# A change to a kernel

A Trainium2 kernel in Tile for eight cores. Each change is traced through the code before it is run; then its result is given, and at the end why.

## The reference

~~~python
import numpy as np
import jax
import jax.numpy as jnp
def _softmax(x, axis=-1):
    return jax.nn.softmax(x, axis=axis)
def _gelu(x):
    return jax.nn.gelu(x, approximate=True)
def _silu(x):
    return jax.nn.silu(x)
def _sigmoid(x):
    return jax.nn.sigmoid(x)
def _layernorm(x, axis=-1, eps=1e-05):
    m = jnp.mean(x, axis=axis, keepdims=True)
    v = jnp.var(x, axis=axis, keepdims=True)
    return (x - m) / jnp.sqrt(v + eps)
def _scatter_add(tgt, idx, src, axis=0):
    return tgt.at[idx].add(src)
def _segment_sum(src, seg, n):
    return jax.ops.segment_sum(src, seg, n)
kernel_name = 'mk_flamingo_gated_d1_seqx_r8_10fcb5'
def setup_float32(seed: int=0):
    np.random.seed(seed)
    _w = jnp.asarray
    def _rec_inputs():
        import jax
        import jax.numpy as jnp
        _rk = jax.random.key(0)
        x = -0.0002928 + 1 * jax.random.normal(jax.random.fold_in(_rk, 1), (16, 128, 128), jnp.float32)
        _lenS = 128 - jax.random.randint(jax.random.fold_in(_rk, 7), (16,), 0, max(1, 128 // 4) + 1, jnp.int32)
        _lenS2 = 128 - jax.random.randint(jax.random.fold_in(_rk, 8), (16,), 0, max(1, 128 // 4) + 1, jnp.int32)
        _ctx_1024P = jax.random.normal(jax.random.fold_in(_rk, 11), (16, 16, 128), jnp.float32)
        _ctx_1024c = jax.random.dirichlet(jax.random.fold_in(_rk, 511), 0.3 * jnp.ones((16,), jnp.float32), (16, 128))
        _ctx_1024t = jnp.einsum('bsk,bkd->bsd', _ctx_1024c, _ctx_1024P)
        _ctx_1024t = _ctx_1024t * jax.lax.rsqrt(jnp.mean(jnp.square(_ctx_1024t)) + 1e-12) * 0.953939
        ctx_1024 = -1.39393e-06 + 0.999914 * (_ctx_1024t + 0.3 * jax.random.normal(jax.random.fold_in(_rk, 611), (16, 128, 128), jnp.float32))
        _g = jax.random.normal(jax.random.fold_in(_rk, 9001), (2, 1), jnp.float32)
        _g = jnp.sign(_g) * jnp.maximum(jnp.abs(_g), 1.0) + (_g == 0) * 1.0
        g_xattn = _g[0]
        g_ffn = _g[1]
        return (x, ctx_1024, g_xattn, g_ffn)
    x, ctx_1024, g_xattn, g_ffn = _rec_inputs()
    def _L0_xattn_setup():
        import jax, jax.numpy as jnp
        import numpy as np
        B, T, D, H = (2, 256, 128, 16)
        DH = D // H
        key = jax.random.key(0)
        ks = jax.random.split(key, 11)
        s = 1.0 / np.sqrt(D)
        return {'q': jax.random.normal(ks[0], (B, T, D), jnp.float32), 'k': jax.random.normal(ks[1], (B, T, D), jnp.float32), 'v': jax.random.normal(ks[2], (B, T, D), jnp.float32), 'wq_w': jax.random.normal(ks[3], (D, D), jnp.float32) * s, 'wq_b': jnp.zeros((D,), jnp.float32), 'wk_w': jax.random.normal(ks[4], (D, D), jnp.float32) * s, 'wk_b': jnp.zeros((D,), jnp.float32), 'wv_w': jax.random.normal(ks[5], (D, D), jnp.float32) * s, 'wv_b': jnp.zeros((D,), jnp.float32), 'wo_w': jax.random.normal(ks[6], (D, D), jnp.float32) * s, 'wo_b': jnp.zeros((D,), jnp.float32)}
    _L0_xattn_all = _L0_xattn_setup()
    _L0_xattn_in = {k: v for k, v in _L0_xattn_all.items() if k in ('wq_w', 'wq_b', 'wk_w', 'wk_b', 'wv_w', 'wv_b', 'wo_w', 'wo_b')}
    del _L0_xattn_all
    def _L0_ffn_setup():
        import jax, jax.numpy as jnp
        import numpy as np
        B, S, D, H, E = (4, 256, 128, 512, 8)
        key = jax.random.key(0)
        ks = jax.random.split(key, 8)
        s_d = 1.0 / np.sqrt(D)
        s_h = 1.0 / np.sqrt(H)
        return {'x': jax.random.normal(ks[0], (B, S, D), dtype=jnp.float32), 'gate_w': jax.random.uniform(ks[1], (E, D), jnp.float32, -s_d, s_d), 'gate_b': jax.random.uniform(ks[2], (E,), jnp.float32, -s_d, s_d), 'w1': jax.random.uniform(ks[3], (E, H, D), jnp.float32, -s_d, s_d), 'b1': jax.random.uniform(ks[4], (E, H), jnp.float32, -s_d, s_d), 'w2': jax.random.uniform(ks[5], (E, D, H), jnp.float32, -s_h, s_h), 'b2': jax.random.uniform(ks[6], (E, D), jnp.float32, -s_h, s_h)}
    _L0_ffn_all = _L0_ffn_setup()
    _L0_ffn_in = {k: v for k, v in _L0_ffn_all.items() if k in ('gate_w', 'gate_b', 'w1', 'b1', 'w2', 'b2')}
    del _L0_ffn_all
    return {'x': x, 'ctx_1024': ctx_1024, 'g_xattn': g_xattn, 'g_ffn': g_ffn, 'L0_xattn_wq_w': _L0_xattn_in['wq_w'], 'L0_xattn_wq_b': _L0_xattn_in['wq_b'], 'L0_xattn_wk_w': _L0_xattn_in['wk_w'], 'L0_xattn_wk_b': _L0_xattn_in['wk_b'], 'L0_xattn_wv_w': _L0_xattn_in['wv_w'], 'L0_xattn_wv_b': _L0_xattn_in['wv_b'], 'L0_xattn_wo_w': _L0_xattn_in['wo_w'], 'L0_xattn_wo_b': _L0_xattn_in['wo_b'], 'L0_ffn_gate_w': _L0_ffn_in['gate_w'], 'L0_ffn_gate_b': _L0_ffn_in['gate_b'], 'L0_ffn_w1': _L0_ffn_in['w1'], 'L0_ffn_b1': _L0_ffn_in['b1'], 'L0_ffn_w2': _L0_ffn_in['w2'], 'L0_ffn_b2': _L0_ffn_in['b2']}
def reference_float32(x, ctx_1024, g_xattn, g_ffn, L0_xattn_wq_w, L0_xattn_wq_b, L0_xattn_wk_w, L0_xattn_wk_b, L0_xattn_wv_w, L0_xattn_wv_b, L0_xattn_wo_w, L0_xattn_wo_b, L0_ffn_gate_w, L0_ffn_gate_b, L0_ffn_w1, L0_ffn_b1, L0_ffn_w2, L0_ffn_b2):
    import jax
    import jax.numpy as jnp
    def _L0_xattn_ref(q, k, v, wq_w, wq_b, wk_w, wk_b, wv_w, wv_b, wo_w, wo_b):
        import jax, jax.numpy as jnp
        import numpy as np
        B, T, D, H = (2, 256, 128, 16)
        DH = D // H
        b, t, d = q.shape
        wq = (q @ wq_w.T + wq_b).reshape(b, t, H, DH)
        wk = (k @ wk_w.T + wk_b).reshape(b, t, H, DH)
        wv = (v @ wv_w.T + wv_b).reshape(b, t, H, DH)
        scores = jnp.einsum('bthd,bshd->bhts', wq, wk) / jnp.sqrt(jnp.float32(DH))
        probs = jax.nn.softmax(scores, axis=-1)
        attn = jnp.einsum('bhts,bshd->bthd', probs, wv)
        attn = attn.reshape(b, t, d)
        return attn @ wo_w.T + wo_b
    def _L0_ffn_ref(x, gate_w, gate_b, w1, b1, w2, b2):
        import jax, jax.numpy as jnp
        import numpy as np
        B, S, D, H, E = (4, 256, 128, 512, 8)
        b, s, d = x.shape
        xf = x.reshape(-1, d)
        logits = xf @ gate_w.T + gate_b
        top1 = jnp.argmax(logits, axis=-1)
        out = jnp.zeros_like(xf)
        n_experts = w1.shape[0]
        for e in range(n_experts):
            h = jax.nn.relu(xf @ w1[e].T + b1[e])
            y = h @ w2[e].T + b2[e]
            out = out + jnp.where((top1 == e)[:, None], y, jnp.zeros((), y.dtype))
        return out.reshape(b, s, d)
    x = x + jnp.tanh(g_xattn[0]) * _L0_xattn_ref(_layernorm(x, axis=-1), ctx_1024, ctx_1024, L0_xattn_wq_w, L0_xattn_wq_b, L0_xattn_wk_w, L0_xattn_wk_b, L0_xattn_wv_w, L0_xattn_wv_b, L0_xattn_wo_w, L0_xattn_wo_b)
    x = x + jnp.tanh(g_ffn[0]) * _L0_ffn_ref(_layernorm(x, axis=-1), L0_ffn_gate_w, L0_ffn_gate_b, L0_ffn_w1, L0_ffn_b1, L0_ffn_w2, L0_ffn_b2)
    return x
_drawn_inputs = setup_float32
def setup_float32(seed=0):
    import zlib
    import numpy as np
    out = dict(_drawn_inputs(seed))
    spreads = {'L0_xattn_wq_b': (0.0, 0.1),
     'L0_xattn_wk_b': (0.0, 0.8),
     'L0_xattn_wv_b': (0.0, 0.1),
     'L0_xattn_wo_b': (0.0, 0.1)}
    factors = {'L0_ffn_b1': 3.234}
    for name, (base, spread) in spreads.items():
        noise = np.random.default_rng([zlib.crc32(name.encode()), seed]).standard_normal(out[name].shape)
        drawn = base * np.exp(spread * noise) if base else spread * noise
        out[name] = jnp.asarray(drawn.astype(out[name].dtype))
    for name, factor in factors.items():
        out[name] = (out[name] * factor).astype(out[name].dtype)
    return out
def setup_inputs():
    return {k: jnp.asarray(v).astype(jnp.bfloat16) for k, v in setup_float32(0).items()}
def reference(**inputs):
    out = reference_float32(**{k: v.astype(jnp.float32) for k, v in inputs.items()})
    return jax.tree.map(lambda v: v.astype(jnp.bfloat16), out)
~~~

## The kernel

This version passes the check below. Lines that stand in the diff are not repeated here, as marked.

~~~python
import numpy as np
import concourse.bass as bass
import concourse.tile as tile
from concourse import mybir
from concourse.masks import make_identity
BF = mybir.dt.bfloat16
F32 = mybir.dt.float32
U32 = mybir.dt.uint32
ACT = mybir.ActivationFunctionType
OP = mybir.AluOpType
AX = mybir.AxisListType
GROUPS = [list(range(8))]
CORES = ("core_a", "core_b", "hbm")
EPS = 1e-5
def input_shard_spec():
    return {
        "x": (CORES, None, None),
        "ctx_1024": (CORES, None, None),
        "L0_ffn_w1": (CORES, None, None),
        "L0_ffn_w2": (CORES, None, None),
    }
def kernel(tc, ins, outs):
    nc = tc.nc
    ins = {k: v[:] for k, v in ins.items()}
    x, ctx = ins["x"], ins["ctx_1024"]
    out = outs[0][:]
    with (
        tc.sbuf_pool(name="const", bufs=1) as cp,
        tc.sbuf_pool(name="work", bufs=1) as wp,
# ... lines 30 to 40 stand in the diff
        wo_sb = wp.tile([128, 128], BF, name="wo_sb")
        w1_sb = wp.tile([128, 4, 128], BF, name="w1_sb")
        w2_sb = wp.tile([128, 512], BF, name="w2_sb")
        bq_r = cp.tile([1, 128], BF, name="bq_r")
        bk_r = cp.tile([1, 128], BF, name="bk_r")
        bv_r = cp.tile([1, 128], BF, name="bv_r")
        bo_r = cp.tile([1, 128], BF, name="bo_r")
# ... lines 48 to 102 stand in the diff
            nc.vector.tensor_scalar(out=e[:], in0=e[:], scalar1=1.0, scalar2=None, op0=OP.add)
            r = cp.tile([128, 1], F32, name="tr" + nm)
# ... lines 105 to 194 stand in the diff
        gsum = cp.tile([8, 1], F32, name="gsum")
        nc.vector.tensor_reduce(out=gsum[:], in_=gate_sb[:], axis=AX.X, op=OP.add)
        gmean = cp.tile([8, 1], F32, name="gmean")
        nc.vector.tensor_scalar(out=gmean[:], in0=gsum[:], scalar1=1.0 / 128, scalar2=None, op0=OP.mult)
        gc = cp.tile([8, 128], F32, name="gc")
        nc.vector.tensor_scalar(out=gc[:], in0=gate_sb[:], scalar1=gmean[:], scalar2=None, op0=OP.subtract)
# ... lines 201 to 321 stand in the diff
~~~

## The check

Each version is built for the chip and then run in the instruction-level simulator with its race detector on. The run must end, and the outputs must be finite and agree with the reference within bounds. A version can fail by a data race, a semaphore race, a deadlock, NaN or inf, wrong values, a read of memory that it has not written, or a refusal by the build. The simulator fills memory that was never written with NaN and refuses most reads of bytes that still belong to an earlier tile. Tile gives a tile its slot at its first write; tiles of one tag take their slots in the order in which the code first writes them, while other ready work may be reordered; a deadlock over slots is found when the kernel is built.

## Change 1, to the kernel above

~~~diff
--- before.py
+++ after.py
@@ -30,11 +30,11 @@
         tc.psum_pool(name="ps", bufs=1) as pp,
     ):
         nbank = [0]
-        def bank(shape, dt=F32, tag="ps", bufs=8, name=None):
+        def bank(shape, dt=F32, tag="m", bufs=2, name=None):
             nbank[0] += 1
             return pp.tile(shape, dt, tag=tag, bufs=bufs, name=name or f"b{nbank[0]}")
+        x_sb = wp.tile([128, 2, 128], BF, name="x_sb")
         ctx_sb = wp.tile([128, 2, 128], BF, name="ctx_sb")
-        x_sb = wp.tile([128, 2, 128], BF, name="x_sb")
         wk_sb = wp.tile([128, 128], BF, name="wk_sb")
         wq_sb = wp.tile([128, 128], BF, name="wq_sb")
         wv_sb = wp.tile([128, 128], BF, name="wv_sb")
@@ -48,55 +48,53 @@
         bo_c = cp.tile([128, 1], BF, name="bo_c")
         gate_sb = cp.tile([8, 128], BF, name="gate_sb")
         gb_r = cp.tile([128, 8], BF, name="gb_r")
-        b1_sb = cp.tile([8, 512], BF, name="b1_sb")
-        b2_sb = cp.tile([8, 128], BF, name="b2_sb")
+        b1_sb = cp.tile([128, 512], BF, name="b1_sb")
+        b2_sb = cp.tile([128, 128], BF, name="b2_sb")
         gx_b = cp.tile([128, 1], BF, name="gx_b")
         gf_b = cp.tile([128, 1], BF, name="gf_b")
         nc.sync.dma_start(out=x_sb[:], in_=x.rearrange("b t d -> t b d"))
         nc.scalar.dma_start(out=ctx_sb[:], in_=ctx.rearrange("b t d -> t b d"))
         nc.sync.dma_start(out=wq_sb[:], in_=ins["L0_xattn_wq_w"])
         nc.scalar.dma_start(out=wk_sb[:], in_=ins["L0_xattn_wk_w"])
-        nc.sync.dma_start(out=w1_sb[:], in_=ins["L0_ffn_w1"].rearrange("e (c h) d -> h (e c) d", c=4))
-        nc.gpsimd.dma_start(out=w2_sb[:], in_=ins["L0_ffn_w2"].rearrange("e d h -> d (e h)"))
         nc.scalar.dma_start(out=wv_sb[:], in_=ins["L0_xattn_wv_w"])
+        nc.scalar.preload_act_table_set("natural_log_exp_and_others")
+        ident = cp.tile([128, 128], BF, name="ident")
+        make_identity(nc, ident[:])
         nc.sync.dma_start(out=bq_r[:], in_=ins["L0_xattn_wq_b"].unsqueeze(0))
         nc.sync.dma_start(out=bk_r[:], in_=ins["L0_xattn_wk_b"].unsqueeze(0))
+        nc.sync.dma_start(out=w1_sb[:], in_=ins["L0_ffn_w1"].rearrange("e (c h) d -> h (e c) d", c=4))
+        nc.gpsimd.dma_start(out=gx_b[:], in_=ins["g_xattn"].unsqueeze(0).broadcast_to([128, 1]))
+        nc.gpsimd.dma_start(out=gate_sb[:], in_=ins["L0_ffn_gate_w"])
+        nc.sync.dma_start(out=w2_sb[:], in_=ins["L0_ffn_w2"].rearrange("e d h -> d (e h)"))
+        nc.sync.dma_start(out=wo_sb[:], in_=ins["L0_xattn_wo_w"])
         nc.sync.dma_start(out=bv_r[:], in_=ins["L0_xattn_wv_b"].unsqueeze(0))
-        nc.sync.dma_start(out=wo_sb[:], in_=ins["L0_xattn_wo_w"])
-        nc.gpsimd.dma_start(out=gate_sb[:], in_=ins["L0_ffn_gate_w"])
-        nc.gpsimd.dma_start(out=gx_b[:], in_=ins["g_xattn"].unsqueeze(0).broadcast_to([128, 1]))
+        nc.sync.dma_start(out=bo_r[:], in_=ins["L0_xattn_wo_b"].unsqueeze(0))
+        nc.gpsimd.dma_start(out=bo_c[:], in_=ins["L0_xattn_wo_b"].unsqueeze(1))
+        nc.gpsimd.dma_start(out=gb_r[:], in_=ins["L0_ffn_gate_b"].unsqueeze(0).broadcast_to([128, 8]))
         nc.gpsimd.dma_start(out=gf_b[:], in_=ins["g_ffn"].unsqueeze(0).broadcast_to([128, 1]))
-        nc.sync.dma_start(out=bo_r[:], in_=ins["L0_xattn_wo_b"].unsqueeze(0))
-        nc.sync.dma_start(out=bo_c[:], in_=ins["L0_xattn_wo_b"].unsqueeze(1))
-        nc.gpsimd.dma_start(out=gb_r[:], in_=ins["L0_ffn_gate_b"].unsqueeze(0).broadcast_to([128, 8]))
-        nc.sync.dma_start(out=b1_sb[:], in_=ins["L0_ffn_b1"])
-        nc.sync.dma_start(out=b2_sb[:], in_=ins["L0_ffn_b2"])
-        ident = cp.tile([128, 128], BF, name="ident")
-        make_identity(nc, ident[:])
+        nc.gpsimd.memset(b1_sb[:], 0.0)
+        nc.gpsimd.memset(b2_sb[:], 0.0)
+        nc.sync.dma_start(out=b1_sb[0:8, :], in_=ins["L0_ffn_b1"])
+        nc.sync.dma_start(out=b2_sb[0:8, :], in_=ins["L0_ffn_b2"])
         ones_r = cp.tile([1, 256], BF, name="ones_r")
         nc.vector.memset(ones_r[:], 1.0)
-        ones_s = cp.tile([128, 32], BF, name="ones_s")
-        nc.vector.memset(ones_s[:], 1.0)
-        mpad = cp.tile([128, 2, 4, 32], BF, name="mpad")
-        nc.vector.memset(mpad[:], 0.0)
+        eps_t = cp.tile([128, 1], F32, name="eps_t")
+        nc.vector.memset(eps_t[:], EPS)
+        mk = [cp.tile([128, 128], BF, name=f"mk{b}") for b in range(2)]
+        for b in range(2):
+            nc.vector.memset(mk[b][:], 0.0)
+        v = wp.tile([128, 2, 16, 9], BF, name="v")
+        nc.vector.memset(v[:, :, :, 8:9], 1.0)
         mask4 = cp.tile([128, 4], F32, name="mask4")
         nc.vector.tensor_reduce(
             out=mask4[:], in_=ident[:].rearrange("p (g j d) -> p j g d", g=4, j=4),
             axis=AX.XY, op=OP.add)
-        sel4 = cp.tile([128, 4], F32, name="sel4")
-        nc.vector.tensor_reduce(
-            out=sel4[:], in_=ident[:].rearrange("p (g r) -> p r g", g=4)[:, 0:4, :],
-            axis=AX.X, op=OP.add)
-        sel = cp.tile([128, 4, 128], BF, name="sel")
-        nc.gpsimd.tensor_copy(out=sel[:], in_=sel4[:].unsqueeze(2).broadcast_to([128, 4, 128]))
         eid = cp.tile([128, 8, 128], BF, name="eid")
         for e in range(8):
-            nc.gpsimd.tensor_scalar(out=eid[:, e, :], in0=ident[:], scalar1=float(e + 1), scalar2=None, op0=OP.mult)
+            nc.gpsimd.tensor_scalar(out=eid[:, e, :], in0=ident[:], scalar1=float(e + 1), scalar2=-1.0, op0=OP.mult, op1=OP.add)
         iota8 = cp.tile([128, 8], F32, name="iota8")
-        nc.gpsimd.iota(iota8[:], pattern=[[1, 8]], base=1, channel_multiplier=0,
+        nc.gpsimd.iota(iota8[:], pattern=[[1, 8]], base=0, channel_multiplier=0,
                        allow_small_or_imprecise_dtypes=True)
-        eps_t = cp.tile([128, 1], F32, name="eps_t")
-        nc.vector.memset(eps_t[:], EPS)
         def tanh_of(g, nm):
             e = cp.tile([128, 1], F32, name="te" + nm)
             nc.scalar.activation(out=e[:], in_=g, func=ACT.Exp, scale=2.0)
@@ -105,90 +103,106 @@
             nc.vector.reciprocal(out=r[:], in_=e[:])
             nc.vector.tensor_scalar(out=r[:], in0=r[:], scalar1=-2.0, scalar2=1.0, op0=OP.mult, op1=OP.add)
             return r
-        tgx = tanh_of(gx_b[:], "x")
-        tgf = tanh_of(gf_b[:], "f")
+        def transposed(src, dst, eng):
+            t = bank([128, 128], BF, tag="m")
+            nc.tensor.transpose(t[:], src, ident[:])
+            if eng is nc.scalar:
+                nc.scalar.copy(out=dst, in_=t[:])
+            else:
+                eng.tensor_copy(out=dst, in_=t[:])
+        def ln_stats(src, nm):
+            st = wp.tile([128, 6], F32, name="st" + nm)
+            mv = wp.tile([128, 2], F32, name="mv" + nm)
+            rs = wp.tile([128, 1], F32, name="rs" + nm)
+            ln = wp.tile([128, 1], F32, name="ln" + nm)
+            nc.vector.bn_stats(out=st[:], in_=src)
+            nc.vector.bn_aggr(out=mv[:], in_=st[:])
+            nc.scalar.activation(out=ln[:], in_=mv[:, 1:2], func=ACT.Ln, bias=eps_t[:])
+            nc.scalar.activation(out=rs[:], in_=ln[:], func=ACT.Exp, scale=-0.5)
+            return mv, rs
+        def ln_apply(src, dst, mv, rs):
+            nc.vector.tensor_scalar(out=dst, in0=src, scalar1=mv[:, 0:1], scalar2=rs[:], op0=OP.subtract, op1=OP.mult)
+        ctxT = wp.tile([128, 256], BF, name="ctxT")
+        xT = wp.tile([128, 256], BF, name="xT")
+        xn = wp.tile([128, 2, 128], BF, name="xn")
+        xnT = [wp.tile([128, 128], BF, name=f"xnT{b}") for b in range(2)]
+        wkT = wp.tile([128, 128], BF, name="wkT")
+        wqT = wp.tile([128, 128], BF, name="wqT")
+        wvT = wp.tile([128, 128], BF, name="wvT")
+        kT = wp.tile([128, 2, 128], BF, name="kT")
+        qm = [wp.tile([128, 4, 128], BF, name=f"qm{b}") for b in range(2)]
+        stats = [ln_stats(x_sb[:, b, :], f"1{b}") for b in range(2)]
+        t = bank([128, 2, 128], BF, tag="m")
+        for b in range(2):
+            nc.tensor.transpose(t[:, b, :], ctx_sb[:, b, :], ident[:])
+        nc.scalar.copy(out=ctxT[:], in_=t[:].rearrange("p b t -> p (b t)"))
+        transposed(wq_sb[:], wqT[:], nc.vector)
+        transposed(wk_sb[:], wkT[:], nc.scalar)
+        for b in range(2):
+            ln_apply(x_sb[:, b, :], xn[:, b, :], *stats[b])
+        for b in range(2):
+            transposed(xn[:, b, :], xnT[b][:], nc.vector)
+        kps = bank([128, 256], tag="m")
+        nc.tensor.matmul(kps[:], lhsT=bk_r[:], rhs=ones_r[:], start=True, stop=False)
+        nc.tensor.matmul(kps[:], lhsT=wkT[:], rhs=ctxT[:], start=False, stop=True)
+        nc.scalar.copy(out=kT[:].rearrange("p b t -> p (b t)"), in_=kps[:])
+        for b in range(2):
+            qps = bank([128, 128], tag="m")
+            nc.tensor.matmul(qps[:], lhsT=bq_r[:], rhs=ones_r[:, 0:128], start=True, stop=False)
+            nc.tensor.matmul(qps[:], lhsT=wqT[:], rhs=xnT[b][:], start=False, stop=True)
+            for j in range(4):
+                if j < 2:
+                    nc.vector.tensor_scalar(out=qm[b][:, j, :], in0=qps[:], scalar1=mask4[:, j:j + 1], scalar2=None, op0=OP.mult)
+                else:
+                    nc.scalar.activation(out=qm[b][:, j, :], in_=qps[:], func=ACT.Copy, scale=mask4[:, j:j + 1])
+        scale = 1.0 / float(np.sqrt(8.0))
+        pT = [[wp.tile([128, 512], BF, name=f"pT{b}{g}") for g in range(4)] for b in range(2)]
+        def scores(b):
+            for g in range(4):
+                r = slice(32 * g, 32 * g + 32)
+                s = bank([128, 4, 128], tag="s", bufs=2)
+                for j in range(4):
+                    nc.tensor.matmul(s[:, j, :], lhsT=qm[b][r, j, :], rhs=kT[r, b, :], start=True, stop=True)
+                nm = wp.tile([128, 4], BF, name=f"nm{b}{g}")
+                nc.vector.tensor_reduce(out=nm[:], in_=s[:], axis=AX.X, op=OP.max, negate=True)
+                st = bank([128, 512], tag="st", bufs=2)
+                nc.tensor.matmul(st[:], lhsT=kT[r, b, :], rhs=qm[b][r].rearrange("p j t -> p (j t)"), start=True, stop=False)
+                for j in range(4):
+                    nc.tensor.matmul(st[:, j * 128:(j + 1) * 128], lhsT=nm[:, j:j + 1].broadcast_to([128, 128]), rhs=ident[:], start=False, stop=(j == 3))
+                nc.scalar.activation(out=pT[b][g][:], in_=st[:], func=ACT.Exp, scale=scale)
+        scores(0)
+        transposed(wv_sb[:], wvT[:], nc.scalar)
+        vps = bank([128, 2, 128], tag="m")
+        for b in range(2):
+            nc.tensor.matmul(vps[:, b, :], lhsT=ones_r[:, 0:128], rhs=bv_r[:], start=True, stop=False)
+            nc.tensor.matmul(vps[:, b, :], lhsT=ctxT[:, b * 128:(b + 1) * 128], rhs=wvT[:], start=False, stop=True)
+        nc.scalar.copy(out=v[:, :, :, 0:8], in_=vps[:].rearrange("p b (h d) -> p b h d", d=8))
         w1all = wp.tile([128, 8, 512], BF, name="w1all")
         w2all = wp.tile([128, 8, 512], BF, name="w2all")
         w1T = wp.tile([128, 512], BF, name="w1T")
         w2T = wp.tile([128, 512], BF, name="w2T")
-        t1 = bank([128, 4, 128], BF)
+        t1 = bank([128, 4, 128], BF, tag="m")
         for c in range(4):
             nc.tensor.transpose(t1[:, c, :], w1_sb[:, c, :], ident[:])
         nc.scalar.copy(out=w1T[:], in_=t1[:].rearrange("p c h -> p (c h)"))
-        t2 = bank([128, 4, 128], BF)
+        t2 = bank([128, 4, 128], BF, tag="m")
         for c in range(4):
             nc.tensor.transpose(t2[:, c, :], w2_sb[:, c * 128:(c + 1) * 128], ident[:])
-        nc.vector.tensor_copy(out=w2T[:], in_=t2[:].rearrange("p c h -> p (c h)"))
+        nc.scalar.copy(out=w2T[:], in_=t2[:].rearrange("p c h -> p (c h)"))
         with tc.collective(replica_groups=GROUPS, shared_outs=[w1all[:], w2all[:]], sems=2) as cc:
             cc.remote_dma_broadcast_einops(w1all[:], w1T[:], remote_sem=cc.sems[0], repeat="R p f -> S p R f")
             cc.remote_dma_broadcast_einops(w2all[:], w2T[:], remote_sem=cc.sems[1], repeat="R p f -> S p R f")
             cc.wait_inc(cc.sems[0], 16, acquire=[w1all[:]])
             cc.wait_inc(cc.sems[1], 16, acquire=[w2all[:]])
-        def transposed(src, dst, eng):
-            t = bank([128, 128], BF)
-            nc.tensor.transpose(t[:], src, ident[:])
-            if eng is nc.scalar:
-                nc.scalar.copy(out=dst, in_=t[:])
-            else:
-                eng.tensor_copy(out=dst, in_=t[:])
-        ctxT = wp.tile([128, 256], BF, name="ctxT")
-        xT = wp.tile([128, 256], BF, name="xT")
-        wkT = wp.tile([128, 128], BF, name="wkT")
-        wqT = wp.tile([128, 128], BF, name="wqT")
-        wvT = wp.tile([128, 128], BF, name="wvT")
-        t = bank([128, 2, 128], BF)
-        for b in range(2):
-            nc.tensor.transpose(t[:, b, :], ctx_sb[:, b, :], ident[:])
-        nc.scalar.copy(out=ctxT[:], in_=t[:].rearrange("p b t -> p (b t)"))
-        transposed(wk_sb[:], wkT[:], nc.scalar)
-        transposed(wq_sb[:], wqT[:], nc.vector)
-        transposed(wv_sb[:], wvT[:], nc.scalar)
-        xn = wp.tile([128, 2, 128], BF, name="xn")
-        def layernorm(src, dst, nm):
-            st = wp.tile([128, 6], F32, name="st" + nm)
-            mv = wp.tile([128, 2], F32, name="mv" + nm)
-            rs = wp.tile([128, 1], F32, name="rs" + nm)
-            nc.vector.bn_stats(out=st[:], in_=src)
-            nc.vector.bn_aggr(out=mv[:], in_=st[:])
-            ln = wp.tile([128, 1], F32, name="ln" + nm)
-            nc.scalar.activation(out=ln[:], in_=mv[:, 1:2], func=ACT.Ln, bias=eps_t[:])
-            nc.scalar.activation(out=rs[:], in_=ln[:], func=ACT.Exp, scale=-0.5)
-            nc.vector.tensor_scalar(out=dst, in0=src, scalar1=mv[:, 0:1], scalar2=rs[:], op0=OP.subtract, op1=OP.mult)
-            return rs
-        for b in range(2):
-            layernorm(x_sb[:, b, :], xn[:, b, :], f"1{b}")
-        xnT = wp.tile([128, 256], BF, name="xnT")
-        t = bank([128, 2, 128], BF)
-        for b in range(2):
-            nc.tensor.transpose(t[:, b, :], xn[:, b, :], ident[:])
-        nc.vector.tensor_copy(out=xnT[:], in_=t[:].rearrange("p b t -> p (b t)"))
-        kT = wp.tile([128, 2, 128], BF, name="kT")
-        kps = bank([128, 256])
-        nc.tensor.matmul(kps[:], lhsT=wkT[:], rhs=ctxT[:], start=True, stop=False)
-        nc.tensor.matmul(kps[:], lhsT=bk_r[:], rhs=ones_r[:], start=False, stop=True)
-        nc.scalar.copy(out=kT[:].rearrange("p b t -> p (b t)"), in_=kps[:])
-        qm = wp.tile([128, 2, 4, 128], BF, name="qm")
-        qps = bank([128, 2, 128])
-        nc.tensor.matmul(qps[:].rearrange("p b t -> p (b t)"), lhsT=wqT[:], rhs=xnT[:], start=True, stop=False)
-        nc.tensor.matmul(qps[:].rearrange("p b t -> p (b t)"), lhsT=bq_r[:], rhs=ones_r[:], start=False, stop=True)
-        for b in range(2):
-            for j in range(4):
-                if j < 2:
-                    nc.vector.tensor_scalar(out=qm[:, b, j, :], in0=qps[:, b, :], scalar1=mask4[:, j:j + 1], scalar2=None, op0=OP.mult)
-                else:
-                    nc.scalar.activation(out=qm[:, b, j, :], in_=qps[:, b, :], func=ACT.Copy, scale=mask4[:, j:j + 1])
-        v = wp.tile([128, 2, 128], BF, name="v")
-        vps = bank([128, 2, 128])
-        for b in range(2):
-            nc.tensor.matmul(vps[:, b, :], lhsT=ctxT[:, b * 128:(b + 1) * 128], rhs=wvT[:], start=True, stop=False)
-            nc.tensor.matmul(vps[:, b, :], lhsT=ones_r[:, 0:128], rhs=bv_r[:], start=False, stop=True)
-        nc.scalar.copy(out=v[:].rearrange("p b t -> p (b t)"), in_=vps[:].rearrange("p b t -> p (b t)"))
-        woT = wp.tile([128, 128], BF, name="woT")
-        transposed(wo_sb[:], woT[:], nc.vector)
-        woTj = wp.tile([128, 4, 128], BF, name="woTj")
-        for j in range(4):
-            nc.gpsimd.tensor_scalar(out=woTj[:, j, :], in0=woT[:], scalar1=mask4[:, j:j + 1], scalar2=None, op0=OP.mult)
-        t = bank([128, 2, 128], BF)
+        tgx = tanh_of(gx_b[:], "x")
+        tgf = tanh_of(gf_b[:], "f")
+        wog = wp.tile([128, 136], BF, name="wog")
+        idg = wp.tile([128, 136], BF, name="idg")
+        nc.gpsimd.tensor_copy(out=idg[:, 0:128], in_=ident[:])
+        t = bank([128, 128], BF, tag="m")
+        nc.tensor.transpose(t[:], wo_sb[:], ident[:])
+        nc.scalar.activation(out=wog[:, 0:128], in_=t[:], func=ACT.Copy, scale=tgx[:])
+        t = bank([128, 2, 128], BF, tag="m")
         for b in range(2):
             nc.tensor.transpose(t[:, b, :], x_sb[:, b, :], ident[:])
         nc.scalar.copy(out=xT[:], in_=t[:].rearrange("p b t -> p (b t)"))
@@ -201,121 +215,98 @@
         ghl = cp.tile([8, 2, 128], BF, name="ghl")
         nc.vector.tensor_copy(out=ghl[:, 0, :], in_=gc[:])
         nc.vector.tensor_tensor(out=ghl[:, 1, :], in0=gc[:], in1=ghl[:, 0, :], op=OP.subtract)
-        t = bank([128, 2, 8], BF)
+        t = bank([128, 2, 8], BF, tag="m")
         for i in range(2):
             nc.tensor.transpose(t[:, i, :], ghl[:, i, :], ident[0:8, 0:8])
         gT = cp.tile([128, 2, 8], BF, name="gT")
         nc.vector.tensor_copy(out=gT[:], in_=t[:])
-        wogp = bank([128, 8])
-        nc.tensor.matmul(wogp[:], lhsT=wo_sb[:], rhs=gT[:, 0, :], start=True, stop=False)
-        nc.tensor.matmul(wogp[:], lhsT=wo_sb[:], rhs=gT[:, 1, :], start=False, stop=True)
-        wogj = cp.tile([128, 4, 8], BF, name="wogj")
-        for j in range(4):
-            nc.vector.tensor_scalar(out=wogj[:, j, :], in0=wogp[:], scalar1=mask4[:, j:j + 1], scalar2=tgx[:], op0=OP.mult, op1=OP.mult)
-        bogp = bank([1, 8])
-        nc.tensor.matmul(bogp[:], lhsT=bo_c[:], rhs=gT[:, 0, :], start=True, stop=False)
-        nc.tensor.matmul(bogp[:], lhsT=bo_c[:], rhs=gT[:, 1, :], start=False, stop=True)
-        bog = cp.tile([1, 8], BF, name="bog")
-        nc.vector.tensor_scalar(out=bog[:], in0=bogp[:], scalar1=tgx[0:1, :], scalar2=None, op0=OP.mult)
-        scale = 1.0 / float(np.sqrt(8.0))
-        pT = wp.tile([128, 2, 4, 512], BF, name="pT")
-        negm = [None, None]
-        for b in range(2):
-            for g in range(4):
-                s = bank([128, 4, 128])
-                r = slice(32 * g, 32 * g + 32)
-                for j in range(4):
-                    nc.tensor.matmul(s[:, j, :], lhsT=qm[r, b, j, :], rhs=kT[r, b, :], start=True, stop=True)
-                nc.vector.tensor_reduce(out=mpad[:, b, g, 0:4], in_=s[:], axis=AX.X, op=OP.max, negate=True)
-            mt = bank([128, 128], BF)
-            nc.tensor.transpose(mt[:], mpad[:, b].rearrange("p g r -> p (g r)"), ident[:])
-            nm = wp.tile([128, 128], BF, name=f"negm{b}")
-            nc.vector.tensor_copy(out=nm[:], in_=mt[:])
-            negm[b] = nm
-            for g in range(4):
-                r = slice(32 * g, 32 * g + 32)
-                st = bank([128, 512])
-                nc.tensor.matmul(st[:], lhsT=kT[r, b, :], rhs=qm[r, b].rearrange("p j t -> p (j t)"), start=True, stop=False)
-                for j in range(4):
-                    nc.tensor.matmul(st[:, j * 128:(j + 1) * 128], lhsT=sel[r, j, :], rhs=nm[r, :], start=False, stop=(j == 3))
-                nc.scalar.activation(out=pT[:, b, g, :], in_=st[:], func=ACT.Exp, scale=scale)
+        nc.vector.tensor_copy(out=idg[:, 128:136], in_=gT[:, 0, :])
+        wogp = bank([128, 8], tag="m")
+        for i in range(2):
+            nc.tensor.matmul(wogp[:], lhsT=wo_sb[:], rhs=gT[:, i, :], start=(i == 0), stop=(i == 1))
+        nc.vector.tensor_scalar(out=wog[:, 128:136], in0=wogp[:], scalar1=tgx[:], scalar2=None, op0=OP.mult)
+        bog = cp.tile([1, 136], BF, name="bog")
+        nc.vector.tensor_scalar(out=bog[:, 0:128], in0=bo_r[:], scalar1=tgx[0:1, :], scalar2=None, op0=OP.mult)
+        bogp = bank([1, 8], tag="m")
+        for i in range(2):
+            nc.tensor.matmul(bogp[:], lhsT=bo_c[:], rhs=gT[:, i, :], start=(i == 0), stop=(i == 1))
+        nc.vector.tensor_scalar(out=bog[:, 128:136], in0=bogp[:], scalar1=tgx[0:1, :], scalar2=None, op0=OP.mult)
+        scores(1)
         x1 = wp.tile([128, 2, 128], F32, name="x1")
-        xn2 = wp.tile([128, 2, 128], BF, name="xn2")
-        an = wp.tile([128, 2, 512], BF, name="an")
-        diagm = wp.tile([128, 2, 8, 128], BF, name="diagm")
-        xm = wp.tile([128, 2, 8, 128], BF, name="xm")
-        mT = wp.tile([8, 2, 128], BF, name="mT")
-        hT = wp.tile([128, 2, 4, 128], BF, name="hT")
-        ysb = wp.tile([128, 2, 8, 128], BF, name="ysb")
-        outsb = wp.tile([128, 2, 128], BF, name="outsb")
-        for b in range(2):
-            av = bank([128, 512])
-            sm = bank([128, 512])
-            for g in range(4):
-                r = slice(32 * g, 32 * g + 32)
-                nc.tensor.matmul(av[r, :], lhsT=v[:, b, r], rhs=pT[:, b, g, :], start=True, stop=True)
-                nc.tensor.matmul(sm[r, :], lhsT=ones_s[:], rhs=pT[:, b, g, :], start=True, stop=True)
-            rc = wp.tile([128, 512], F32, name=f"rc{b}")
-            nc.vector.reciprocal(out=rc[:], in_=sm[:])
-            nc.vector.tensor_tensor(out=an[:, b, :], in0=av[:], in1=rc[:], op=OP.mult)
-            yo = bank([128, 128])
-            u = bank([128, 8])
-            for j in range(4):
-                a = an[:, b, j * 128:(j + 1) * 128]
-                nc.tensor.matmul(yo[:], lhsT=a, rhs=woTj[:, j, :], start=(j == 0), stop=False)
-                nc.tensor.matmul(u[:], lhsT=a, rhs=wogj[:, j, :], start=(j == 0), stop=False)
-            nc.tensor.matmul(yo[:], lhsT=ones_r[:, 0:128], rhs=bo_r[:], start=False, stop=True)
-            for i in range(2):
-                nc.tensor.matmul(u[:], lhsT=xT[:, b * 128:(b + 1) * 128], rhs=gT[:, i, :], start=False, stop=False)
-            nc.tensor.matmul(u[:], lhsT=ones_r[:, 0:128], rhs=bog[:], start=False, stop=True)
-            nc.vector.scalar_tensor_tensor(out=x1[:, b, :], in0=yo[:], scalar=tgx[:], in1=x_sb[:, b, :], op0=OP.mult, op1=OP.add)
-            rs = layernorm(x1[:, b, :], xn2[:, b, :], f"2{b}")
+        xn2 = [wp.tile([128, 128], BF, name=f"xn2{b}") for b in range(2)]
+        an = [wp.tile([128, 16, 8], BF, name=f"an{b}") for b in range(2)]
+        anT = [wp.tile([128, 128], BF, name=f"anT{b}") for b in range(2)]
+        diagm = [wp.tile([128, 8, 128], BF, name=f"diagm{b}") for b in range(2)]
+        xm = [[wp.tile([128, 4, 128], BF, name=f"xm{b}{h}") for h in range(2)] for b in range(2)]
+        mT = [wp.tile([128, 128], BF, name=f"mT{b}") for b in range(2)]
+        hT = [[wp.tile([128, 2, 128], BF, name=f"hT{b}{h}") for h in range(2)] for b in range(2)]
+        ysb = [[wp.tile([128, 4, 128], BF, name=f"ysb{b}{h}") for h in range(2)] for b in range(2)]
+        outsb = [wp.tile([128, 128], BF, name=f"outsb{b}") for b in range(2)]
+        def attend(b):
+            xp1 = bank([128, 136], tag="x1", bufs=2)
+            xTb = xT[:, b * 128:(b + 1) * 128]
+            nc.tensor.matmul(xp1[:], lhsT=xTb, rhs=idg[:], start=True, stop=False)
+            nc.tensor.matmul(xp1[:, 128:136], lhsT=xTb, rhs=gT[:, 1, :], start=False, stop=False)
+            nc.tensor.matmul(xp1[:], lhsT=ones_r[:, 0:128], rhs=bog[:], start=False, stop=False)
+            av = bank([128, 16, 9], tag="m")
+            for h in range(16):
+                nc.tensor.matmul(av[:, h, :], lhsT=pT[b][h // 4][:, (h % 4) * 128:(h % 4 + 1) * 128], rhs=v[:, b, h, :], start=True, stop=True)
+            rc = wp.tile([128, 16, 1], F32, name=f"rc{b}")
+            nc.vector.reciprocal(out=rc[:], in_=av[:, :, 8:9])
+            nc.vector.tensor_tensor(out=an[b][:], in0=av[:, :, 0:8], in1=rc[:].broadcast_to([128, 16, 8]), op=OP.mult)
+            transposed(an[b][:].rearrange("p h d -> p (h d)"), anT[b][:], nc.vector)
+            nc.tensor.matmul(xp1[:], lhsT=anT[b][:], rhs=wog[:], start=False, stop=True)
+            mv, rs = ln_stats(xp1[:, 0:128], f"2{b}")
+            nc.scalar.copy(out=x1[:, b, :], in_=xp1[:, 0:128])
             lg = wp.tile([128, 8], F32, name=f"lg{b}")
-            nc.vector.scalar_tensor_tensor(out=lg[:], in0=u[:], scalar=rs[:], in1=gb_r[:], op0=OP.mult, op1=OP.add)
+            nc.vector.scalar_tensor_tensor(out=lg[:], in0=xp1[:, 128:136], scalar=rs[:], in1=gb_r[:], op0=OP.mult, op1=OP.add)
             m8 = wp.tile([128, 8], F32, name=f"m8{b}")
             i8 = wp.tile([128, 8], U32, name=f"i8{b}")
-            i1 = wp.tile([128, 1], F32, name=f"i1{b}")
-            mk = wp.tile([128, 8], BF, name=f"mk{b}")
             nc.vector.max(out=m8[:], in_=lg[:])
+            ln_apply(xp1[:, 0:128], xn2[b][:], mv, rs)
             nc.vector.max_index(out=i8[:], in_max=m8[:], in_values=lg[:])
-            nc.vector.tensor_scalar(out=i1[:], in0=i8[:, 0:1], scalar1=1.0, scalar2=None, op0=OP.add)
-            nc.vector.tensor_scalar(out=diagm[:, b], in0=eid[:], scalar1=i1[:], scalar2=None, op0=OP.is_equal)
-            nc.vector.tensor_scalar(out=mk[:], in0=iota8[:], scalar1=i1[:], scalar2=None, op0=OP.is_equal)
-            tp = bank([8, 128], BF)
-            nc.tensor.transpose(tp[:], mk[:], ident[:])
-            nc.scalar.copy(out=mT[:, b, :], in_=tp[:])
             for hf in range(2):
-                xp = bank([128, 4, 128])
-                nc.tensor.matmul(xp[:], lhsT=xn2[:, b, :], rhs=diagm[:, b, 4 * hf:4 * hf + 4, :], start=True, stop=True)
-                if hf == 0:
-                    nc.vector.tensor_copy(out=xm[:, b, 0:4, :], in_=xp[:])
-                else:
-                    nc.scalar.copy(out=xm[:, b, 4:8, :], in_=xp[:])
-        for b in range(2):
-            hp = bank([128, 4, 128])
+                nc.vector.tensor_scalar(out=diagm[b][:, 4 * hf:4 * hf + 4, :], in0=eid[:, 4 * hf:4 * hf + 4, :], scalar1=i8[:, 0:1], scalar2=None, op0=OP.is_equal)
+            nc.vector.tensor_scalar(out=mk[b][:, 0:8], in0=iota8[:], scalar1=i8[:, 0:1], scalar2=None, op0=OP.is_equal)
+            for hf in range(2):
+                xp = bank([128, 4, 128], tag="m")
+                nc.tensor.matmul(xp[:], lhsT=xn2[b][:], rhs=diagm[b][:, 4 * hf:4 * hf + 4, :], start=True, stop=True)
+                nc.vector.tensor_copy(out=xm[b][hf][:, 0:2, :], in_=xp[:, 0:2, :])
+                nc.scalar.copy(out=xm[b][hf][:, 2:4, :], in_=xp[:, 2:4, :])
+            transposed(mk[b][:], mT[b][:], nc.scalar)
+        def ffn(b):
+            hp = [bank([128, 2, 128], tag="st", bufs=2) for _ in range(2)]
+            for e in range(4):
+                for c in range(4):
+                    nc.tensor.matmul(hp[c // 2][:, c % 2, :], lhsT=w1all[:, e, c * 128:(c + 1) * 128], rhs=xm[b][0][:, e, :], start=(e == 0), stop=False, skip_group_check=True)
             for c in range(4):
-                for e in range(8):
-                    nc.tensor.matmul(hp[:, c, :], lhsT=w1all[:, e, c * 128:(c + 1) * 128], rhs=xm[:, b, e, :], start=(e == 0), stop=False)
-                nc.tensor.matmul(hp[:, c, :], lhsT=b1_sb[:, c * 128:(c + 1) * 128], rhs=mT[:, b, :], start=False, stop=True)
-            nc.scalar.activation(out=hT[:, b], in_=hp[:], func=ACT.Relu)
+                nc.tensor.matmul(hp[c // 2][:, c % 2, :], lhsT=b1_sb[:, c * 128:(c + 1) * 128], rhs=mT[b][:], start=False, stop=False, skip_group_check=True)
+                for e in range(4, 8):
+                    nc.tensor.matmul(hp[c // 2][:, c % 2, :], lhsT=w1all[:, e, c * 128:(c + 1) * 128], rhs=xm[b][1][:, e - 4, :], start=False, stop=(e == 7), skip_group_check=True)
+                if c == 1:
+                    nc.vector.tensor_scalar(out=hT[b][0][:], in0=hp[0][:], scalar1=0.0, scalar2=None, op0=OP.max)
+                if c == 3:
+                    nc.scalar.activation(out=hT[b][1][:], in_=hp[1][:], func=ACT.Relu)
+            fp = bank([128, 128], tag="m")
             for hf in range(2):
-                yp = bank([128, 4, 128])
+                yp = bank([128, 4, 128], tag="s", bufs=2)
                 for c in range(4):
-                    nc.tensor.matmul(yp[:], lhsT=hT[:, b, c, :],
+                    nc.tensor.matmul(yp[:], lhsT=hT[b][c // 2][:, c % 2, :],
                                      rhs=w2all[:, 4 * hf:4 * hf + 4, c * 128:(c + 1) * 128],
                                      start=(c == 0), stop=(c == 3))
-                if hf == 0:
-                    nc.vector.tensor_copy(out=ysb[:, b, 0:4, :], in_=yp[:])
-                else:
-                    nc.scalar.copy(out=ysb[:, b, 4:8, :], in_=yp[:])
-            fp = bank([128, 128])
+                nc.vector.tensor_copy(out=ysb[b][hf][:, 0:2, :], in_=yp[:, 0:2, :])
+                nc.scalar.copy(out=ysb[b][hf][:, 2:4, :], in_=yp[:, 2:4, :])
+            nc.tensor.matmul(fp[:], lhsT=mT[b][:], rhs=b2_sb[:], start=True, stop=False)
             for e in range(8):
-                nc.tensor.matmul(fp[:], lhsT=diagm[:, b, e, :], rhs=ysb[:, b, e, :], start=(e == 0), stop=False)
-            nc.tensor.matmul(fp[:], lhsT=mT[:, b, :], rhs=b2_sb[:], start=False, stop=True)
-            nc.vector.scalar_tensor_tensor(out=outsb[:, b, :], in0=fp[:], scalar=tgf[:], in1=x1[:, b, :], op0=OP.mult, op1=OP.add)
-        every = wp.tile([128, 8, 256], BF, name="every")
-        with tc.collective(replica_groups=GROUPS, shared_outs=[every[:]], sems=1) as cc:
-            (recv,) = cc.sems
-            cc.remote_dma_broadcast_einops(every[:], outsb[:].rearrange("p b d -> p (b d)"), remote_sem=recv, repeat="R p f -> S p R f")
-            cc.wait_inc(recv, 16, acquire=[every[:]])
-        nc.sync.dma_start(out=out.rearrange("(r b) t d -> t (r b) d", r=8), in_=every[:].rearrange("p r (b d) -> p (r b) d", b=2))
+                nc.tensor.matmul(fp[:], lhsT=diagm[b][:, e, :], rhs=ysb[b][e // 4][:, e % 4, :], start=False, stop=(e == 7))
+            nc.vector.scalar_tensor_tensor(out=outsb[b][:], in0=fp[:], scalar=tgf[:], in1=x1[:, b, :], op0=OP.mult, op1=OP.add)
+        attend(0)
+        attend(1)
+        every = [wp.tile([64, 8, 256], BF, name=f"every{b}") for b in range(2)]
+        with tc.collective(replica_groups=GROUPS, shared_outs=[every[0][:], every[1][:]], sems=2) as cc:
+            for b in range(2):
+                ffn(b)
+                cc.remote_dma_broadcast_einops(every[b][:], outsb[b][:], remote_sem=cc.sems[b], repeat="R (p w) f -> S p R (w f)", sizes={"w": 2})
+                cc.wait_inc(cc.sems[b], 16, acquire=[every[b][:]])
+                nc.sync.dma_start(
+                    out=out.rearrange("(r b) (p w) d -> b p r (w d)", b=2, w=2)[b], in_=every[b][:])
~~~

### Trace

**1. The diff, hunk by hunk.**
- `bank`: default tag is now `m` with 2 bufs. Other tags are `s`, `st` and `x1`, 2 bufs each.
- Inputs: `b1_sb` and `b2_sb` grow to 128 partitions, with a memset and an 8-row DMA. DMA queues are reshuffled.
- Constants: `mk[b]` [128,128] is zeroed, `v` gains a ninth column of ones, `eid` and `iota8` become zero-based, and `sel`, `mpad` and `ones_s` go.
- Attention: `qm[b]`, `pT[b][g]` and `nm` are split per use. The shift by the maximum uses `ident`.
- Output projection: `wog`, `idg` and `bog` are 136 wide.
- `attend(b)`: accumulates in `xp1`, and `av` is token-major.
- `ffn(b)`: `hp` is split into two tiles of [128,2,128], with the expert loop outside the chunk loop.
- Final collective: two sends into `every[b]` [64,8,256], two semaphores.

**2. PSUM space and slots.** The four tags hold 2+2+2+2 = 8 banks. The largest tile, `st` [128,512] F32, is 2048 bytes, one bank; `av` is 16·9·4 = 576 bytes. Could slots deadlock? In `attend`, `av` takes `m`, the transpose takes the other `m` slot, and `xp1` sits in its own tag. In `ffn`, `fp` is declared before `yp` but first written after both `yp` tiles, and they use `s`. The `hp` pair fills both `st` slots, released by the two ReLUs; `ffn(1)` reuses them afterwards. No cycle appears.

**3. Scores.** For g=0, `s[:, j, :]` is four separate start/stop matmuls into one bank. Each start clears the others' bits but no later matmul accumulates there, so the data stand. `nm` is [t, j]. With `lhsT=nm[:, j:j + 1].broadcast_to([128, 128])` and `rhs=ident[:]`, output [s,t] is the sum over p of nm[p,j]·ident[p,t] = nm[t,j], the shift wanted along the free axis. The `st` group opens with one start over all 512 columns; the four slices then add where bits are set. A K=32 matmul and a K=128 matmul share this bank; the Trainium skill has MATMULs starting and ending in program order, and its row-tile hazard concerns different row tiles of one tiling mode. Nothing printed turns this into a fault.

**4. Values.** `vps` fills `v[:, :, :, 0:8]`, and `nc.vector.memset(v[:, :, :, 8:9], 1.0)` fills the rest, so `av[:, h, 8]` is the softmax sum. Head h=5 reads `pT[b][1]` columns 128..255, matching g=1, j=1. `rc` [128,16,1] broadcasts to [128,16,8]; only `av` is a PSUM input.

**5. The joint x1/logit group.** `xp1` starts over 136 columns, then adds to 128:136, then the whole width twice. The one start writes all 136 columns and sets their bits, so every later write adds. `idg` gets columns 0:128 on GpSimd and 128:136 from `gT`; `wog` and `bog` have both parts written before `attend(0)`. The algebra gives x + tanh·(attention) and its product with the centred gate. Mean subtraction drops out because `gc` rows sum to zero.

**6. Routing.** `eid` is e on the diagonal and −1 elsewhere; comparison with `i8` in 0..7 selects only the diagonal. `i8` is uint32 used as a pointer scalar; the skill's scalar-operand page lets VectorE read any 4-byte dtype and convert it. `mk[b]` columns 8..127 are zeroed, so `mT` rows 8..127 are zero, and the padding rows of `b1_sb` and `b2_sb` are memset before the DMA. No unwritten byte enters K=128.

**7. `ffn`, the interleaved groups.** `hp[0]` holds c=0 in columns 0..127 and c=1 in columns 128..255 of one bank; `hp[1]` holds c=2 and c=3. The lines are `for e in range(4):`, `for c in range(4):` and `start=(e == 0)`. Do groups open at once in one bank destroy each other?
- e=0, c=0: start clears the bank's bits, writes columns 0..127 and sets their bits.
- e=0, c=1: start clears the bits of the whole bank, including columns 0..127, then writes 128..255 and sets those.
- e=0, c=2 and c=3: the same in the other bank, leaving c=2 with clear bits.
- e=1, c=0: `start=False` finds clear bits, so it overwrites columns 0..127. The e=0 product is gone.
- e=1, c=1: the bits are set, so it adds.
- e=1, c=2: overwrites. c=3: adds.
- e=2, e=3, the bias and e=4..7: all bits set, all add.

The skill's PSUM page describes this: the second start in a bank × quadrant makes the first group's next matmul overwrite its partial sum, with no error raised. `skip_group_check=True` changes no bit. The passing code had c outside e, so each chunk finished before the next start.

**8. Size of the loss.** `xm[b][0][:, 0, :]` is nonzero only for tokens routed to expert 0. For those, hidden chunks 0 and 2 (256 of 512 units) hold only `relu(b1)`. Their FFN output moves by an amount of the order of the FFN output itself, times |tanh| ≥ 0.76. About one token in eight is affected on every core. The values stay finite: the overwritten data are valid, merely incomplete.

**9. Remaining places.** `fp` has one start and ten-odd adds on the full tile, sound. `yp` starts per tile over the full bank, sound. `outsb` viewed as `(p w) f` makes the send's source step partitions in a later dimension; the skill warns of such SBUF-side patterns for DMAs, but how the broadcast builder splits it is not printed, so no verdict rests there. The output view `(r b) (p w) d -> b p r (w d)` yields [64,8,256] per b and matches `every[b]`; token 2p+w lands correctly. Each semaphore waits for 16 on its own broadcast.

**10. Weighing.** The one certain fault is step 7: it occurs on every schedule, because PE keeps program order and both chunks lie in one bank. It needs no race and raises no error. The send's partition view is a lesser doubt and would also show as values. The forecast is finite outputs that differ from the reference for tokens of expert 0; the remaining uncertainty is how loose the bounds are.

Verdict before the run: it gives wrong values (chance of passing: 17 in 100).

### Result

The version gave wrong values.

~~~text
AssertionError: relative error 4.676215e-02 > 2e-2
assert 0.04676214662948957 < 0.02
~~~

## Trying a fix

Step 7 found it: the relative error 4.676215e-02, over the 2e-2 bound, comes from `start=(e == 0)` on the odd chunk clearing its neighbour's written-bits. Only the first matmul in each `hp` bank may start; the odd chunk then overwrites at clear bits.

~~~diff
--- before.py
+++ after.py
@@ -279,5 +279,5 @@
             for e in range(4):
                 for c in range(4):
-                    nc.tensor.matmul(hp[c // 2][:, c % 2, :], lhsT=w1all[:, e, c * 128:(c + 1) * 128], rhs=xm[b][0][:, e, :], start=(e == 0), stop=False, skip_group_check=True)
+                    nc.tensor.matmul(hp[c // 2][:, c % 2, :], lhsT=w1all[:, e, c * 128:(c + 1) * 128], rhs=xm[b][0][:, e, :], start=(e == 0 and c % 2 == 0), stop=False, skip_group_check=True)
             for c in range(4):
                 nc.tensor.matmul(hp[c // 2][:, c % 2, :], lhsT=b1_sb[:, c * 128:(c + 1) * 128], rhs=mT[b][:], start=False, stop=False, skip_group_check=True)
~~~

Chunks 0 and 2 clear their banks at e=0; chunks 1 and 3 then find clear bits, overwrite and set them, and every later matmul adds. Slots, buffers and counts stay unchanged. The patch relies on the even chunk preceding the odd one in the tensor queue, as written. A wrong send layout would likely have cost more than 4.7e-2, so a second value fault seems unlikely, though a smaller one could remain. Chance of passing: 88 in 100.

The patched version passed the check.

The run confirms that one start per `hp` bank brings the values within bounds; it was not run on a chip. It does not measure how much error remains. The patch cures the fault: the expert-0 products are now kept. It adds no wait and gives up no part of the change, since the loop over experts 0 to 3 stays outside the chunk loop. No other printed place opens two interleaved groups in one bank.

## Why change 1 failed

The rule is the Trainium skill's, PSUM page: a start clears the written-bits, not the data, of its whole bank over the quadrants written. It is measured on trn2, so a chip would lose the same products.

The trace in hindsight. Step 7 decided it and holds. One count is false: step 9 gives `fp` "one start and ten-odd adds", while the code has one start (`b2_sb`) and eight adds, one per expert. Step 1 is too broad where it puts "the expert loop outside the chunk loop": that holds for experts 0 to 3 only, while `for e in range(4, 8):` stands inside `for c in range(4):`.

Step 8's "About one token in eight" is an estimate, since no routing counts are printed. Step 9's doubt about the `(p w) f` source view is settled for the simulator: the patched version keeps that send and passes. Step 3's K=32 and K=128 matmuls in one `st` bank also remain there; their behaviour on a chip is not shown by these runs.

To carry over. When a loop exchange interleaves accumulation groups that share a PSUM bank and the same quadrants, check that no start is issued there while an open group still has matmuls to add. Start on the first matmul issued there alone is enough if the groups use disjoint columns; on trn2, zeroing the region with VectorE first and giving no matmul a start works too. Separate columns alone do not protect an open group from another group's start.
